# Neighbour search rebuilt: bf16 column codes held in PSUM and a VectorE multiply in place of the TensorE score matmuls

A Trainium2 kernel in raw Bass, reviewed for correctness before it was run.

## The reference

~~~python
import numpy as np
import jax
import jax.numpy as jnp
def _softmax(x, axis=-1):
    return jax.nn.softmax(x, axis=axis)
def _gelu(x):
    return jax.nn.gelu(x, approximate=True)
def _silu(x):
    return jax.nn.silu(x)
def _sigmoid(x):
    return jax.nn.sigmoid(x)
def _layernorm(x, axis=-1, eps=1e-5):
    m = jnp.mean(x, axis=axis, keepdims=True)
    v = jnp.var(x, axis=axis, keepdims=True)
    return (x - m) / jnp.sqrt(v + eps)
def _scatter_add(tgt, idx, src, axis=0):
    return tgt.at[idx].add(src)
def _segment_sum(src, seg, n):
    return jax.ops.segment_sum(src, seg, n)
kernel_name = 'mk_adj_resnorm_d2_adj_256_531f40'
def setup_inputs(seed: int = 0):
    np.random.seed(seed)
    _w = jnp.asarray
    def _rec_inputs():
        import jax
        import jax.numpy as jnp
        _gk = jax.random.key(seed)
        x = -0.0005146 + 1 * jax.random.normal(jax.random.fold_in(_gk, 1), (8, 2048, 256), jnp.float32)
        _a = jax.random.bernoulli(jax.random.fold_in(_gk, 2), 0.00390625, (8, 2048, 2048))
        adj = _a.astype(jnp.int32)
        return x, adj
    x, adj = _rec_inputs()
    def _L0_gnn_setup():
        import jax, jax.numpy as jnp
        import numpy as np
        B, N, C, OUT, S = (4, 2048, 256, 256, 25)
        DENSITY = 0.008
        key = jax.random.key(seed)
        kA, kX, kW = jax.random.split(key, 3)
        A = jax.random.bernoulli(kA, DENSITY, (B, N, N)).astype(jnp.int32)
        X = jax.random.normal(kX, (B, N, C), dtype=jnp.float32)
        W = jax.random.normal(kW, (2 * C, OUT), dtype=jnp.float32) * np.float32(1.0 / np.sqrt(2 * C))
        b = jnp.zeros((OUT,), dtype=jnp.float32)
        return {'A': A, 'X': X, 'W': W, 'b': b}
    _L0_gnn_all = _L0_gnn_setup()
    _L0_gnn_in = {k: v for k, v in _L0_gnn_all.items() if k in ('W', 'b', )}
    del _L0_gnn_all
    def _L1_gnn_setup():
        import jax, jax.numpy as jnp
        import numpy as np
        B, N, IN_F, OUT_F, H, NUM_EDGE_TYPES = (16, 512, 256, 256, 8, 50)
        HEAD_DIM = OUT_F // H
        LN_EPS = 1e-05
        key = jax.random.key(seed)
        ks = jax.random.split(key, 8)
        x = jax.random.normal(ks[0], (B, N, IN_F), dtype=jnp.float32)
        adj = jax.random.randint(ks[1], (B, N, N), 0, 2, dtype=jnp.int32)
        edge_types = jax.random.randint(ks[2], (B, N, N), 0, NUM_EDGE_TYPES, dtype=jnp.int32)
        W = jax.random.normal(ks[3], (IN_F, OUT_F), dtype=jnp.float32) / np.sqrt(IN_F)
        a1 = jax.random.normal(ks[4], (HEAD_DIM,), dtype=jnp.float32) / np.sqrt(HEAD_DIM)
        a2 = jax.random.normal(ks[5], (HEAD_DIM,), dtype=jnp.float32) / np.sqrt(HEAD_DIM)
        edge_emb = jax.random.normal(ks[6], (NUM_EDGE_TYPES, H), dtype=jnp.float32) * 0.02
        edge_emb = edge_emb.at[0].set(0.0)
        ln_gamma = jnp.ones((OUT_F,), dtype=jnp.float32)
        ln_beta = jnp.zeros((OUT_F,), dtype=jnp.float32)
        return {'x': x, 'adj': adj, 'edge_types': edge_types, 'W': W, 'a1': a1, 'a2': a2, 'edge_emb': edge_emb, 'ln_gamma': ln_gamma, 'ln_beta': ln_beta}
    _L1_gnn_all = _L1_gnn_setup()
    _L1_gnn_in = {k: v for k, v in _L1_gnn_all.items() if k in ('W', 'a1', 'a2', 'edge_emb', 'ln_gamma', 'ln_beta', )}
    del _L1_gnn_all
    return {
        "x": x,
        "adj": adj,
        "L0_gnn_W": _L0_gnn_in["W"],
        "L0_gnn_b": _L0_gnn_in["b"],
        "L1_gnn_W": _L1_gnn_in["W"],
        "L1_gnn_a1": _L1_gnn_in["a1"],
        "L1_gnn_a2": _L1_gnn_in["a2"],
        "L1_gnn_edge_emb": _L1_gnn_in["edge_emb"],
        "L1_gnn_ln_gamma": _L1_gnn_in["ln_gamma"],
        "L1_gnn_ln_beta": _L1_gnn_in["ln_beta"],
    }
def reference(x, adj, L0_gnn_W, L0_gnn_b, L1_gnn_W, L1_gnn_a1, L1_gnn_a2, L1_gnn_edge_emb, L1_gnn_ln_gamma, L1_gnn_ln_beta):
    import jax
    import jax.numpy as jnp
    def _L0_gnn_ref(A, X, W, b):
        import jax, jax.numpy as jnp
        import numpy as np
        B, N, C, OUT, S = (4, 2048, 256, 256, 25)
        DENSITY = 0.008
        mask = A != 0
        neg_inf = jnp.float32(-jnp.inf)
        pri = -jnp.arange(N, dtype=jnp.float32)
        scores = jnp.where(mask, pri, neg_inf)
        vals, idx = jax.lax.top_k(scores, S)
        valid = vals > neg_inf
        feats = jax.vmap(lambda x, i: x[i])(X, idx)
        feats = jnp.where(valid[..., None], feats, neg_inf)
        agg = feats.max(axis=2)
        degree = mask.sum(axis=-1)
        agg = jnp.where((degree <= S)[..., None], jnp.maximum(agg, 0.0), agg)
        h = jnp.concatenate([X, agg], axis=-1)
        out = jax.nn.relu(jnp.einsum('bnf,fo->bno', h, W) + b)
        return out
    def _L1_gnn_ref(x, adj, edge_types, W, a1, a2, edge_emb, ln_gamma, ln_beta):
        import jax, jax.numpy as jnp
        import numpy as np
        B, N, IN_F, OUT_F, H, NUM_EDGE_TYPES = (16, 512, 256, 256, 8, 50)
        HEAD_DIM = OUT_F // H
        LN_EPS = 1e-05
        Bx, Nx, _ = x.shape
        Wh = (x @ W).reshape(Bx, Nx, H, HEAD_DIM)
        s1 = jnp.einsum('bnhd,d->bnh', Wh, a1)
        s2 = jnp.einsum('bnhd,d->bnh', Wh, a2)
        e = s1[:, :, None, :] + s2[:, None, :, :] + edge_emb[edge_types]
        e = jnp.where(e > 0, e, 0.2 * e)
        e = jnp.where((adj == 0)[..., None], jnp.float32(-1000000000.0), e)
        alpha = jax.nn.softmax(e, axis=2)
        h = jnp.einsum('bijh,bjhd->bihd', alpha, Wh).reshape(Bx, Nx, OUT_F)
        mu = jnp.mean(h, axis=-1, keepdims=True)
        var = jnp.mean(jnp.square(h - mu), axis=-1, keepdims=True)
        hn = (h - mu) * jax.lax.rsqrt(var + LN_EPS) * ln_gamma + ln_beta
        return jax.nn.elu(hn)
    x = _layernorm(x + _L0_gnn_ref(adj, x, L0_gnn_W, L0_gnn_b), axis=-1)
    x = _layernorm(x + _L1_gnn_ref(x, adj, adj, L1_gnn_W, L1_gnn_a1, L1_gnn_a2, L1_gnn_edge_emb, L1_gnn_ln_gamma, L1_gnn_ln_beta), axis=-1)
    return x
_drawn_inputs = setup_inputs
def setup_inputs(seed=0):
    import zlib
    import numpy as np
    out = dict(_drawn_inputs(seed))
    spreads = {'L0_gnn_b': (0.0, 0.1), 'L1_gnn_ln_gamma': (1.0, 0.2), 'L1_gnn_ln_beta': (0.0, 0.1)}
    factors = {'L1_gnn_edge_emb': 8.0}
    for name, (base, spread) in spreads.items():
        noise = np.random.default_rng([zlib.crc32(name.encode()), seed]).standard_normal(out[name].shape)
        drawn = base * np.exp(spread * noise) if base else spread * noise
        out[name] = jnp.asarray(drawn.astype(out[name].dtype))
    for name, factor in factors.items():
        out[name] = (out[name] * factor).astype(out[name].dtype)
    return out
~~~

## The kernel before

This version passed the check below.

Parts that the change does not touch are left out, as marked.

~~~python
import numpy as np
import concourse.bass as bass
from concourse import mybir
from contextlib import ExitStack
F32 = mybir.dt.float32
BF16 = mybir.dt.bfloat16
I32 = mybir.dt.int32
ALU = mybir.AluOpType
ACT = mybir.ActivationFunctionType
AX = mybir.AxisListType.X
P = 128
B, N, C = 8, 2048, 256
H, DH = 8, 32
T = N // P
TILES = B * T
TOP = 25
WORDS = 32
DCODE = 32
CH = N // 8
CAND = 8 * 8
ROW = C + H
SENT = C + WORDS
MARK = 4096.0
FAR = -1.0e30
LOWEST = -3.0e38
EPS = 1e-5
SLOTS = [24, 13, 12, 11, 10, 10, 9, 9, 8, 8, 7, 7, 6, 6, 5, 4]
WIDEST = max(SLOTS)
FULL = 16
TOPS = 32
PACKED = P // TOPS
GATHERS = [FULL + (SLOTS[0] - FULL) // PACKED] + SLOTS[1:]
LATER = T + 5
AHEAD = T + 6
LAG0 = 4
LAG1 = 4
ROUNDS = TILES + LATER + 3
FLAGS_AT = TILES + 2
RING = 55
X1_KEPT = 38
CONSTS0 = 7
CONSTS = 46
def tile0(i):
    return i // T, i % T
def tile1(j):
    b, w = j // T, j % T
    return b, (w if b == B - 1 else T - 1 - w)
def place_tiles():
    at, order = 0, []
    where, before = {}, {}
    for r in range(TILES + LATER):
        for layer, i in ((0, r), (1, r - LATER)):
            if not 0 <= i < TILES:
                continue
            k = SLOTS[(tile1(i) if layer else tile0(i))[1]]
            if at + k > RING:
                at = 0
            last = [0, 0]
            for la, ib, lo, hi in order:
                if lo < at + k and at < hi:
                    last[la] = max(last[la], ib + 1)
            last[layer] = max(last[layer], i - 3)
            where[layer, i], before[layer, i] = at, tuple(last)
            order.append((layer, i, at, at + k))
            at += k
    return where, before
RING_AT, RING_FREE = place_tiles()
# ... lines 68 to 70 left out
def build(nc, x, adj, w0, b0, w1, a1, a2, emb, gamma, beta, out):
    ctx = ExitStack()
    with ctx:
        def sb(name, shape, dt=F32):
            return ctx.enter_context(nc.sbuf_tensor(name, shape, dt))
        def pb(name, shape):
            return ctx.enter_context(nc.psum_tensor(name, shape, F32))
        def sem(name):
            return ctx.enter_context(nc.semaphore(name))
        sorted_d = nc.dram_tensor("sorted_d", (B * N, SENT), F32).ap()
        table_d = [nc.dram_tensor(f"table_d{b}", (N, ROW), F32).ap() for b in range(B)]
        x_rows = x.rearrange("b n c -> (b n) c")
        adj_rows = adj.rearrange("b n m -> (b n) m")
        out_rows = out.rearrange("b n c -> (b n) c")
        adj_i = [sb(f"adj_i{q}", [P, N], I32) for q in range(2)]
        adj_h = [sb(f"adj_h{q}", [P, N], BF16) for q in range(2)]
        cand = sb("cand", [P, CAND])
        lists = sb("lists", [P, T * WORDS])
        found = sb("found", [P, T])
        lost = sb("lost", [P, T])
        degree = sb("degree", [P, TILES])
        degc = sb("degc", [P, T])
        onehot = sb("onehot", [P, DCODE * T], BF16)
        tot_s = sb("tot_s", [P, 4], BF16)
        rprod = sb("rprod", [P, DCODE * T])
        rank = sb("rank", [P, T])
        rank_i = sb("rank_i", [P, T], I32)
        pay = sb("pay", [P, T * SENT])
        idx_cur = [sb(f"idx_cur{q}", [P, T * WORDS], I32) for q in range(2)]
        idx_loc = [sb(f"idx_loc{q}", [P, T * WORDS], I32) for q in range(3)]
        top_cur = [sb(f"top_cur{q}", [P, 2], I32) for q in range(2)]
        top_loc = [sb(f"top_loc{q}", [P, 2], I32) for q in range(3)]
        own_out = sb("own_out", [P, TILES], I32)
        over = sb("over", [P, B])
        bad = sb("bad", [P, 2 * T])
        bad_t = sb("bad_t", [P, 1])
        flag_in = sb("flag_in", [P, B])
        flag_i = sb("flag_i", [1, B + 1], I32)
        degf = [sb(f"degf{q}", [P, T]) for q in range(3)]
        has = sb("has", [P, 6])
        ring = sb("ring", [P, RING * ROW])
        xs = [sb(f"xs{q}", [P, C]) for q in range(4)]
        agg = [sb(f"agg{q}", [P, C]) for q in range(2)]
# ... lines 114 to 122 left out
        val = [sb(f"val{q}", [P, T * WIDEST]) for q in range(2)]
        e = sb("e", [P, WIDEST * H])
        mx = sb("mx", [P, H])
        su = sb("su", [P, H])
# ... lines 127 to 138 left out
        w1_s = sb("w1_s", [P, 2, ROW + H])
        b0_s = sb("b0_s", [1, C])
        emb_s = sb("emb_s", [P, H])
        a1_s = sb("a1_s", [P, DH])
        a2_s = sb("a2_s", [P, DH])
        gam = sb("gam", [P, C])
        bet = sb("bet", [P, C])
        ident = sb("ident", [P, P])
        ones = sb("ones", [P, P])
        mark_h = sb("mark_h", [P, P], BF16)
        ones_h = sb("ones_h", [P, P], BF16)
        cols_h = sb("cols_h", [64, N], BF16)
        later_h = sb("later_h", [P, 4 * DCODE * T], BF16)
        below_h = sb("below_h", [P, P], BF16)
        c_i = sb("c_i", [P, 2 * DCODE + T + B], I32)
        drev = sb("drev", [P, DCODE])
        kno = sb("kno", [P, DCODE])
        own0 = sb("own0", [P, T])
        slots_c = sb("slots_c", [P, T])
        least_c = sb("least_c", [P, T])
        graph_base = sb("graph_base", [P, B])
        g_heat = ring[:, 0:N]
        g_mask = pay[:, 0:N]
        g_rows = ring[:, N:N + TOP * C]
        g_tab = ring[:, N + TOP * C:N + TOP * C + T * ROW]
        g_x1 = x1k[:, 0:T * C]
        g_value = x1k[:, T * C:T * C + N]
        g_heat_t = adj_i[1][:, :].bitcast(F32)
        g_top = sb("g_top", [P, WORDS])
        g_fill = sb("g_fill", [P, WORDS])
        g_idx = sb("g_idx", [P, WORDS], I32)
        g_deg = sb("g_deg", [P, T])
        g_lone = sb("g_lone", [P, 2])
        g_self = sb("g_self", [P, T * H])
        g_sums = sb("g_sums", [P, H])
        g_peak = sb("g_peak", [P, 1])
        score_p = [pb(f"score_p{h}", [P, N // 2]) for h in range(2)]
        turn_p = pb("turn_p", [P, 2 * C])
        lin_p = pb("lin_p", [P, 2 * C])
        wh_p = pb("wh_p", [P, 2 * C])
        att_p = pb("att_p", [P, 2 * C])
        pr = wh_p[:, ROW + H:ROW + H + WIDEST * H]
        weights_ld = sem("weights_ld")
        consts_done = sem("consts_done")
        weights_done = sem("weights_done")
        adj_ld = [sem(f"adj_ld{q}") for q in range(2)]
        cast_done = sem("cast_done")
        score_ready = sem("score_ready")
        score_used = sem("score_used")
        onehot_ready = sem("onehot_ready")
        tot_ready = sem("tot_ready")
        tot_copied = sem("tot_copied")
        rank_ready = sem("rank_ready")
        rank_used = sem("rank_used")
        pay_ready = sem("pay_ready")
        list_out = sem("list_out")
        pay_ld = sem("pay_ld")
        xs_ld = [sem(f"xs_ld{q}") for q in range(4)]
# ... lines 197 to 259 left out
        g_skipped = sem("g_skipped")
        def need(eng, s, value):
            if value > 0:
                eng.wait_ge(s, value)
# ... lines 264 to 296 left out
        def _(sp):
# ... lines 298 to 301 left out
            def load_idx(g):
# ... lines 303 to 307 left out
                for q in range(PACKED):
                    word = C + FULL + 2 * q
                    sp.dma_start(top_cur[g % 2][TOPS * q:TOPS * (q + 1), :],
                                 sorted_d[g * N:g * N + TOPS, word:word + 2].bitcast(I32)).then_inc(idx_ld, 16)
            def load_pay(g):
                need(sp, list_out, 16 * T * g)
# ... lines 314 to 322 left out
            sp.dma_start(b0_s[:, :], b0.rearrange("(a n) -> a n", a=1)).then_inc(weights_ld, 16)
            sp.dma_start(a1_s[:, :], a1.rearrange("(a n) -> a n", a=1).broadcast_to([P, DH])).then_inc(weights_ld, 16)
            sp.dma_start(a2_s[:, :], a2.rearrange("(a n) -> a n", a=1).broadcast_to([P, DH])).then_inc(weights_ld, 16)
            sp.dma_start(gam[:, :], gamma.rearrange("(a n) -> a n", a=1).broadcast_to([P, C])).then_inc(weights_ld, 16)
            sp.dma_start(bet[:, :], beta.rearrange("(a n) -> a n", a=1).broadcast_to([P, C])).then_inc(weights_ld, 16)
            sp.dma_start(emb_s[:, :], emb[1:2, :].broadcast_to([P, H])).then_inc(weights_ld, 16)
            for n in range(2, 8):
                load_adj(n)
            sp.wait_ge(consts_done, CONSTS)
            load_pay(0)
            for n in range(8, T + 4):
# ... lines 334 to 370 left out
        @block.gpsimd
        def _(pool):
            steps = 0
            def step(last):
                nonlocal steps
                steps += 1
                last.then_inc(consts_done, 1)
                pool.wait_ge(consts_done, steps)
            cols_i = ring[:, 0:N].bitcast(I32)
            step(pool.memset(mark_h[:, :], 0.0))
            step(pool.memset(ones_h[:, :], 1.0))
            step(pool.memset(cols_i[0:64, :], 0))
            step(pool.affine_select(out=mark_h[:, :], in_=mark_h[:, :], compare_op=ALU.not_equal,
                                    fill=MARK, base=0, pattern=[[-1, P]], channel_multiplier=1))
            step(pool.iota(cols_i[0:1, :], pattern=[[-8, N // 8], [0, 8]], base=N, channel_multiplier=0))
            step(pool.iota(cols_i[32:33, :], pattern=[[0, N // 8], [-1, 8]], base=0, channel_multiplier=0))
            step(pool.tensor_copy(cols_h[:, :], cols_i[0:64, :]))
            assert steps == CONSTS0
            step(pool.memset(ident[:, :], 0.0))
            step(pool.memset(ones[:, :], 1.0))
            for u in range(T):
                step(pool.memset(slots_c[:, u:u + 1], float(SLOTS[u] if u else FULL)))
            step(pool.memset(slots_c[0:TOPS, 0:1], float(SLOTS[0])))
            step(pool.memset(least_c[:, :], 0.5))
            step(pool.memset(least_c[:, T - 1:T], -1.0))
            step(pool.memset(later_h[:, :], 1.0))
            step(pool.memset(below_h[:, :], 1.0))
            step(pool.memset(pay[:, :], 0.0))
            step(pool.iota(c_i[:, 0:DCODE], pattern=[[-1, DCODE]], base=DCODE - 1, channel_multiplier=0))
            step(pool.iota(c_i[:, DCODE:2 * DCODE], pattern=[[1, DCODE]], base=0, channel_multiplier=0))
            step(pool.iota(c_i[:, 2 * DCODE:2 * DCODE + T], pattern=[[P, T]], base=0, channel_multiplier=1))
            step(pool.iota(c_i[:, 2 * DCODE + T:2 * DCODE + T + B], pattern=[[N, B]], base=0, channel_multiplier=0))
            step(pool.affine_select(out=ident[:, :], in_=ident[:, :], compare_op=ALU.not_equal,
                                    fill=1.0, base=0, pattern=[[-1, P]], channel_multiplier=1))
            step(pool.tensor_copy(drev[:, :], c_i[:, 0:DCODE]))
            step(pool.tensor_copy(kno[:, :], c_i[:, DCODE:2 * DCODE]))
            step(pool.memset(kno[:, 0:1], -1.0))
            step(pool.tensor_copy(own0[:, :], c_i[:, 2 * DCODE:2 * DCODE + T]))
            step(pool.tensor_copy(graph_base[:, :], c_i[:, 2 * DCODE + T:2 * DCODE + T + B]))
            for c in range(4):
                step(pool.affine_select(out=later_h[:, 512 * c:512 * (c + 1)],
                                        in_=later_h[:, 512 * c:512 * (c + 1)], compare_op=ALU.is_gt,
                                        fill=0.0, base=-P * c, pattern=[[1, 512]], channel_multiplier=-1))
            step(pool.affine_select(out=below_h[:, :], in_=below_h[:, :], compare_op=ALU.is_gt,
                                    fill=0.0, base=0, pattern=[[1, P]], channel_multiplier=-1))
            assert steps == CONSTS
            def scatter_lists(g):
                pool.wait_ge(pay_ready, g + 1)
                pool.wait_ge(pay_ld, 16 * (g + 1))
                for t in range(T):
                    pool.indirect_dma_start(
                        out=sorted_d, out_offset=bass.IndirectOffsetOnAxis(ap=rank_i[:, t:t + 1], axis=0),
                        in_=pay[:, t * SENT:(t + 1) * SENT], in_offset=None,
                        bounds_check=None).then_inc(list_out, 16)
            def gather(layer, i):
                b, u = tile1(i) if layer else tile0(i)
# ... lines 427 to 436 left out
                for k in range(GATHERS[u]):
                    pool.indirect_dma_start(
                        out=to[:, k * width:(k + 1) * width], out_offset=None, in_=source,
                        in_offset=bass.IndirectOffsetOnAxis(ap=idx_at(layer, b, u, k), axis=0),
                        bounds_check=None).then_inc(rows_ld[layer][i % 4], 16)
            def scatter_table(i):
                b, u = tile0(i)
                pool.wait_ge(tab_ready, i + 1)
                pool.indirect_dma_start(
                    out=table_d[b], out_offset=bass.IndirectOffsetOnAxis(ap=idx_at(1, b, u, 30), axis=0),
                    in_=tab[i % 4][:, :], in_offset=None, bounds_check=None).then_inc(tab_out[i % 4], 16)
            def scatter_out(j):
                b, u = tile1(j)
                pool.wait_ge(final_ready, j + 1)
                pool.indirect_dma_start(
                    out=out_rows, out_offset=bass.IndirectOffsetOnAxis(ap=own_out[:, b * T + u:b * T + u + 1], axis=0),
                    in_=res[j % 4][:, :], in_offset=None, bounds_check=None).then_inc(final_out[j % 4], 16)
            gathers = pool.alloc_register("gathers")
            pool.reg_mov(gathers, 0)
# ... lines 456 to 469 left out
            def body(b):
                take(pool, g_go)
                pool.iota(adj_i[1][:, :], pattern=[[-1, N]], base=int(MARK) + N, channel_multiplier=0)
                pool.drain()
                pool.tensor_copy(g_value, adj_i[1][:, :])
                pool.drain()
                pool.sem_inc(g_value_ready, 1)
                with pool.Fori(0, T) as t:
                    take(pool, g_idx_ready)
                    for k in range(TOP):
                        pool.indirect_dma_start(
                            out=g_rows[:, k * C:(k + 1) * C], out_offset=None, in_=x_rows,
                            in_offset=bass.IndirectOffsetOnAxis(ap=g_idx[:, k:k + 1], axis=0),
                            bounds_check=None).then_inc(g_gather, 16)
                    pool.reg_add(gathers, gathers, 16 * TOP)
                    pool.wait_ge(g_gather, gathers)
                    pool.sem_inc(g_rows_ready, 1)
            general(pool, body)
        @block.scalar
        def _(act):
            def cast(n):
                q = n % 2
                act.wait_ge(adj_ld[q], 16 * (n // 2 + 1))
                if n < AHEAD + 3:
                    need(act, score_ready, 2 * n - 2)
                act.activation(adj_h[q][:, :], adj_i[q][:, :], ACT.Copy,
                               accum_out=degree[:, n:n + 1]).then_inc(cast_done, 1)
            def totals(g):
                act.wait_ge(tot_ready, g + 1)
                act.activation(tot_s[:, :], turn_p[:, 0:4], ACT.Copy).then_inc(tot_copied, 1)
            def turn(i):
                act.wait_ge(turned, i + 1)
                act.activation(h_t[:, 0:C], turn_p[:, 0:C], ACT.Copy)
                act.activation(h_t[:, C:2 * C], turn_p[:, C:2 * C], ACT.Relu).then_inc(h_ready, 1)
# ... lines 504 to 510 left out
            def table(i):
                b, u = tile0(i)
                act.wait_ge(wh_ready, i + 1)
                need(act, tab_out[i % 4], 16 * (i // 4))
                act.activation(tab[i % 4][:, :], wh_p[:, 0:ROW], ACT.Copy)
                act.activation(self_s[b % 3][:, u * H:(u + 1) * H], wh_p[:, ROW:ROW + H], ACT.Copy)\
# ... lines 517 to 594 left out
                    act.drain()
                    act.activation(neg[:, :], neg[:, :], ACT.Exp, scale=-1.0)
                    act.drain().then_inc(g_elu, 1)
                    take(act, g_var)
                    act.activation(std[:, 0:1], var[:, 0:1], ACT.Sqrt)
                    act.drain().then_inc(g_std, 1)
            general(act, body)
        @block.tensor
        def _(pe):
            def scores(n):
                q = n % 2
                if n < AHEAD + 3:
                    pe.wait_ge(cast_done, n + 1)
                need(pe, score_used, 2 * n)
                for h in range(2):
                    for c in range(2):
                        o = score_p[h][:, 512 * c:512 * (c + 1)]
                        at = slice(1024 * h + 512 * c, 1024 * h + 512 * (c + 1))
                        pe.matmul(o, mark_h[:, :], adj_h[q][:, at], start=True, stop=False)
                        last = pe.matmul(o, ones_h[0:64, :], cols_h[:, at], start=False, stop=True)
                    last.then_inc(score_ready, 1)
            def totals(g):
                pe.wait_ge(onehot_ready, g + 1)
                for c in range(4):
                    last = pe.matmul(turn_p[:, c:c + 1], onehot[:, P * c:P * (c + 1)], ones_h[:, 0:1],
                                     start=True, stop=True)
                last.then_inc(tot_ready, 1)
            def ranks(g):
                pe.wait_ge(tot_copied, g + 1)
                for c in range(4):
                    pe.matmul(turn_p[:, :], tot_s[:, c:c + 1].broadcast_to([P, P]),
                              later_h[:, 512 * c:512 * (c + 1)], start=(c == 0), stop=False)
                pe.matmul(turn_p[:, :], below_h[:, :], onehot[:, :], start=False, stop=True)\
                    .then_inc(rank_ready, 1)
            def turn(i):
# ... lines 630 to 656 left out
            def mean(b):
                pe.wait_ge(xsum_ready, b + 1)
                for c in range(2):
                    last = pe.matmul(turn_p[:, 0:C], xmean[:, c:c + 1].broadcast_to([P, P]), w1_s[:, c, 0:C],
                                     start=(c == 0), stop=(c == 1))
                last.then_inc(mean_summed, 1)
# ... lines 663 to 665 left out
                pe.wait_ge(weighted, j + 1)
                rows = ring_tile(1, j)
                r3 = rows.rearrange("p (k c) -> p k c", c=ROW)
                for s in range(0, k, 2):
                    n = min(2, k - s)
                    on = P if u or s < FULL else TOPS
                    last = pe.matmul(att_p[:, 0:n * C], ident[0:on, :], r3[0:on, s:s + n, 0:C],
                                     start=(s == 0), stop=(s + 2 >= k))
                last.then_inc(att_ready, 1)
            pe.wait_ge(consts_done, CONSTS0)
            for n in range(T):
                scores(n)
            pe.wait_ge(consts_done, CONSTS)
            totals(0)
            ranks(0)
            for n in range(T, AHEAD + 1):
                scores(n)
            pe.wait_ge(weights_ld, 16 * 8)
            pe.wait_ge(weights_done, 1)
            for r in range(ROUNDS - 1):
                j = r - LATER
                n = r + AHEAD
                if first(r):
                    for g in range(1, B):
                        if (r - 1 + AHEAD) == T * g + T - 1:
                            pe.wait_ge(rank_used, g + 1)
                    if r == 0:
# ... lines 693 to 698 left out
                if first(r):
                    linear(r)
                if first(r - 1):
                    heads(r - 1)
                if first(j) and j % T == 0:
                    mean(j // T)
                sort = first(n) and n % T == T - 1
                if sort:
                    totals(n // T)
                if first(n + 1):
                    scores(n + 1)
                if sort:
                    ranks(n // T)
                if first(j):
                    attend(j)
                if r == FLAGS_AT:
                    pe.wait_ge(flag_put, 1)
                    pe.matmul(turn_p[0:1, 0:B], ones[:, 0:1], flag_in[:, :], start=True, stop=True)\
                        .then_inc(flag_summed, 1)
            def body(b):
                with pe.Fori(0, T) as t:
# ... lines 720 to 726 left out
                    take(pe, g_h)
                    pe.matmul(lin_p[:, 0:C], ones[0:1, :], b0_s[0:1, :], start=True, stop=False)
                    for c in range(4):
                        last = pe.matmul(lin_p[:, 0:C], h_t[:, P * c:P * (c + 1)], w0_s[:, c, :],
                                         start=False, stop=(c == 3))
                    last.then_inc(g_lin, 1)
                    take(pe, g_x1_ready)
# ... lines 734 to 769 left out
        def _(dve):
# ... lines 771 to 773 left out
            def normal(dst, src, j):
                return v.tensor_scalar(dst, src, mv[:, 2 * j:2 * j + 1], rstd[:, j:j + 1],
                                       ALU.subtract, ALU.mult)
            def score_weights():
                dve.wait_ge(weights_ld, 16 * 8)
                settle()
                for a_s, to in ((a2_s, C), (a1_s, ROW)):
                    for c in range(2):
                        prod = rprod[:, C * c:C * (c + 1)].rearrange("p (h d) -> p h d", d=DH)
                        v.tensor_tensor(prod, w1_s[:, c, 0:C].rearrange("p (h d) -> p h d", d=DH),
                                        a_s[:, :].unsqueeze(1).broadcast_to([P, H, DH]), ALU.mult)
                    settle()
                    for c in range(2):
                        prod = rprod[:, C * c:C * (c + 1)].rearrange("p (h d) -> p h d", d=DH)
                        v.tensor_reduce(w1_s[:, c, to:to + H], prod, AX, ALU.add)
                    settle()
                v.drain().then_inc(weights_done, 1)
            def top_lists(src, put, rounds):
                for r in range(rounds):
                    v.max(put(r), src)
                    settle()
                    if r < rounds - 1:
                        v.match_replace(src, put(r), src, 0.0)
                        settle()
            def search(n):
                t = n % T
                settle()
                for h in range(2):
                    dve.wait_ge(score_ready, 2 * n + h + 1)
                    for c in range(4):
                        at = 8 * (4 * h + c)
                        last = v.max(cand[:, at:at + 8], score_p[h][:, CH * c:CH * (c + 1)])
                    last.then_inc(score_used, 1)
                settle()
                top_lists(cand[:, :], lambda r: lists[:, t * WORDS + 8 * r:t * WORDS + 8 * r + 8], WIDEST // 8)
            def rank_a(g):
                l3 = lists[:, :].rearrange("p (t k) -> p t k", k=WORDS)
                f3 = rprod[:, :].rearrange("p (t k) -> p t k", k=WORDS)
                p3 = pay[:, :].bitcast(I32).rearrange("p (t k) -> p t k", k=SENT)[:, :, C:SENT]
                settle()
                v.tensor_scalar(degc[:, :], degree[:, g * T:(g + 1) * T], float(DCODE - 1), None, ALU.min)
                v.tensor_scalar(f3[:, :, 0:WIDEST], l3[:, :, 0:WIDEST], MARK, None, ALU.is_gt)
                settle()
                v.tensor_reduce(found[:, :], f3[:, :, 0:WIDEST], AX, ALU.add)
                v.tensor_tensor(onehot[:, :].rearrange("p (d t) -> p d t", t=T),
                                degc[:, :].unsqueeze(1).broadcast_to([P, DCODE, T]),
                                drev[:, :].unsqueeze(2).broadcast_to([P, DCODE, T]), ALU.is_equal)\
                    .then_inc(onehot_ready, 1)
                settle()
                v.tensor_tensor(lost[:, :], found[:, :], degree[:, g * T:(g + 1) * T], ALU.is_lt)
                v.scalar_tensor_tensor(f3, l3, MARK, l3[:, :, 0:1].broadcast_to([P, T, WORDS]),
                                       ALU.is_le, ALU.mult)
                settle()
                v.scalar_tensor_tensor(lists[:, :], lists[:, :], MARK, lists[:, :], ALU.is_gt, ALU.mult)
                v.tensor_reduce(over[:, g:g + 1], lost[:, :], AX, ALU.max)
                settle()
                v.tensor_tensor(lists[:, :], lists[:, :], rprod[:, :], ALU.add)
                settle()
                v.tensor_scalar(lists[:, :], lists[:, :], -1.0, MARK + N, ALU.mult, ALU.add)
                settle()
                need(dve, list_out, 16 * T * g)
                v.tensor_scalar(p3[:, :, 0:WIDEST], l3[:, :, 0:WIDEST], float(N - 1), float(g * N),
                                ALU.min, ALU.add)
                v.tensor_scalar(p3[:, :, 30], own0[:, :], float(g * N), None, ALU.add)
                v.tensor_copy(p3[:, :, 31], degree[:, g * T:(g + 1) * T])
            def rank_b(g):
                settle()
                dve.wait_ge(rank_ready, g + 1)
                v.tensor_tensor(rprod[:, :], turn_p[:, :], onehot[:, :], ALU.mult).then_inc(rank_used, 1)
                settle()
                v.tensor_reduce(rank[:, :], rprod[:, :].rearrange("p (d t) -> p t d", t=T), AX, ALU.add)
                settle()
                v.tensor_scalar(rank_i[:, :], rank[:, :], float(g * N), None, ALU.add)\
                    .then_inc(pay_ready, 1)
            def check_graph(b):
                q = b % 3
                dve.wait_ge(idx_ld, 16 * (1 + PACKED) * (b + 1))
                words = idx_cur[b % 2][:, :].rearrange("p (u k) -> p u k", k=WORDS)
                v.tensor_copy(degf[q][:, :], words[:, :, 31])
                v.tensor_copy(own_out[:, b * T:(b + 1) * T], words[:, :, 30])
                v.tensor_scalar(idx_loc[q][:, :], idx_cur[b % 2][:, :], float(-b * N), None, ALU.add)
                v.tensor_scalar(top_loc[q][:, :], top_cur[b % 2][:, :], float(-b * N), None, ALU.add)
                settle()
                v.tensor_tensor(bad[:, 0:T], degf[q][:, :], slots_c[:, :], ALU.is_gt)
# ... lines 858 to 888 left out
            def graph_terms(b):
# ... lines 890 to 894 left out
                s3 = self_s[q][:, :].rearrange("p (u h) -> p u h", h=H)
                v.tensor_tensor(s3, s3, emb_s[:, :].unsqueeze(1).broadcast_to([P, T, H]), ALU.add)
                v.tensor_tensor(val[b % 2][:, :].rearrange("p (u k) -> p u k", k=WIDEST),
                                degf[q][:, :].unsqueeze(2).broadcast_to([P, T, WIDEST]),
                                kno[:, 0:WIDEST].unsqueeze(1).broadcast_to([P, T, WIDEST]), ALU.is_gt)
                settle()
            def steps(r):
                i, j, n = r, r - LATER, r + AHEAD
                i1, j1, j2, j3 = r - 1, j - 1, j - 2, j - 3
                t = n % T
                def best(c):
                    at = t * WORDS + 8 * c
                    return lists[:, at:at + 8]
                if r:
                    dve.wait_ge(std_ready, r)
                    v.reciprocal(rstd[:, :], std[:, :])
                if first(j2):
                    v.scalar_tensor_tensor(tz[:, :], att_s[j2 % 2][:, :], mv[:, 2:3], gam[:, :],
                                           ALU.subtract, ALU.mult)
                if first(n):
                    for h in range(2):
                        dve.wait_ge(score_ready, 2 * n + h + 1)
                        for c in range(4):
                            at = 8 * (4 * h + c)
                            last = v.max(cand[:, at:at + 8], score_p[h][:, CH * c:CH * (c + 1)])
                        last.then_inc(score_used, 1)
                settle()
                if first(i1):
                    normal(x1_at(i1), z0[:, :], 0).then_inc(x1_ready, 1)
                if first(j2):
                    v.scalar_tensor_tensor(z2[:, :], tz[:, :], rstd[:, 1:2], bet[:, :],
                                           ALU.mult, ALU.add).then_inc(z2_ready, 1)
                if first(j3):
                    need(dve, final_out[j3 % 4], 16 * (j3 // 4))
                    normal(res[j3 % 4][:, :], y2[:, :], 2).then_inc(final_ready, 1)
                if first(n):
                    v.max(best(0), cand[:, :])
                if r == ROUNDS - 1:
                    return
# ... lines 934 to 942 left out
                if first(n):
                    v.match_replace(cand[:, :], best(0), cand[:, :], 0.0)
                if first(j):
                    dve.wait_ge(rows_ld[1][j % 4], gathered(1, j))
# ... lines 947 to 974 left out
                if first(j1):
# ... lines 976 to 978 left out
                    if u1 == T - 1:
# ... lines 980 to 985 left out
                        v.scalar_tensor_tensor(att_s[j1 % 2][:, :], mean_wh[b1 % 2][:, :],
                                               has[:, 2 * q + 1:2 * q + 2], att_s[j1 % 2][:, :],
                                               ALU.mult, ALU.add)
                if first(j2):
                    dve.wait_ge(elu_ready, j2 + 1)
                    v.scalar_tensor_tensor(y2[:, :], z2[:, :], 0.0, neg[:, :], ALU.max, ALU.add)
                if first(n) or first(j2) or first(j1):
                    settle()
                if first(n) and t == T - 1:
                    rank_a(n // T)
                if first(i):
                    dve.wait_ge(lin_ready, i + 1)
                    v.scalar_tensor_tensor(z0[:, :], lin_p[:, 0:C], 0.0, xs[i % 4][:, :], ALU.max, ALU.add)\
                        .then_inc(z_ready, 1)
                if first(j1):
                    v.bn_stats(stats[:, 6:12], att_s[j1 % 2][:, :])
                if first(j2):
                    b2, u2 = tile1(j2)
                    v.scalar_tensor_tensor(y2[:, :], y2[:, :], -1.0, x1_at(b2 * T + u2), ALU.add, ALU.add)
                settle()
                if first(i):
                    v.bn_stats(stats[:, 0:6], z0[:, :])
                if first(j2):
                    v.bn_stats(stats[:, 12:18], y2[:, :])
                settle()
                for x, there in enumerate((i, j1, j2)):
                    if first(there):
                        v.bn_aggr(mv[:, 2 * x:2 * x + 2], stats[:, 6 * x:6 * x + 6])
                if first(j):
                    p3 = pr[:, 0:k * H].rearrange("p (k h) -> p k h", h=H)
                    g4 = g3[:, :, 0:C].rearrange("p k (h d) -> p k h d", d=DH)
                    dve.wait_ge(exp_ready, j + 1)
                    v.tensor_tensor(p3, p3, val[b % 2][:, u * WIDEST:u * WIDEST + k].unsqueeze(2)
                                    .broadcast_to([P, k, H]), ALU.mult)
                settle()
                v.tensor_scalar(var[:, :], mv[:, :].rearrange("p (j k) -> p j k", k=2)[:, :, 1], EPS, None, ALU.add)\
                    .then_inc(var_ready, 1)
                if first(j):
# ... lines 1024 to 1026 left out
                    settle()
                    v.tensor_tensor(p3, p3, su[:, :].unsqueeze(1).broadcast_to([P, k, H]), ALU.mult)
                    settle()
                    w = k if u else FULL
                    if u == 0:
                        v.tensor_tensor(g4[0:TOPS, FULL:], g4[0:TOPS, FULL:], p3[0:TOPS, FULL:, :].unsqueeze(3)
                                        .broadcast_to([TOPS, k - FULL, H, DH]), ALU.mult)
                        settle()
                    v.tensor_tensor(g4[:, 0:w], g4[:, 0:w], p3[:, 0:w, :].unsqueeze(3)
                                    .broadcast_to([P, w, H, DH]), ALU.mult).then_inc(weighted, 1)
            v.memset(mv[:, :], 1.0)
            v.memset(e[:, FULL * H:], FAR)
            v.memset(lists[:, :], 0.0)
            for n in range(T):
                search(n)
            dve.wait_ge(consts_done, CONSTS)
            rank_a(0)
            rank_b(0)
            score_weights()
            for n in range(T, AHEAD):
                search(n)
            for r in range(ROUNDS):
                j, n = r - LATER, r + AHEAD
                if first(r):
                    if r % T == 0:
                        settle()
                        check_graph(r // T)
                    max_tile(r)
                steps(r)
                if first(n) and n % T == T - 1:
                    rank_b(n // T)
# ... lines 1058 to 1168 left out
_INS = ["x", "adj", "L0_gnn_W", "L0_gnn_b", "L1_gnn_W", "L1_gnn_a1", "L1_gnn_a2",
        "L1_gnn_edge_emb", "L1_gnn_ln_gamma", "L1_gnn_ln_beta"]
def kernel(**inputs):
# ... lines 1172 to 1177 left out
    for name in _INS:
        a = _np.ascontiguousarray(inputs[name])
        arrays[f"in_{name}_dram"] = a
        args.append(nc.dram_tensor(f"in_{name}_dram", a.shape, _mybir.dt.from_np(a.dtype),
                                   kind="ExternalInput").ap())
    out = nc.dram_tensor("out_dram", (B, N, C), _mybir.dt.float32, kind="ExternalOutput").ap()
# ... lines 1184 to 1187 left out
~~~

## The change

The old search used four TensorE matmul pairs per tile to build `4096*adj + (N - c)` in PSUM, and VectorE then took its eight-wide maxima from there. The new version gives each column a positive bf16 number whose bit pattern falls by one per column and keeps the packed row of codes in `score_p[0]`. Each cast adjacency tile is multiplied by it into an SBUF tile `marked`. The column is recovered from the fp32 bits of the winning codes, so TensorE drops out of the search, and one semaphore, `cast_used`, replaces the score pair.

~~~diff
--- before.py
+++ after.py
@@ -20,8 +20,9 @@
 CAND = 8 * 8
 ROW = C + H
 SENT = C + WORDS
 MARK = 4096.0
+FIRST = 143 * P - 1
 FAR = -1.0e30
 LOWEST = -3.0e38
 EPS = 1e-5
 SLOTS = [24, 13, 12, 11, 10, 10, 9, 9, 8, 8, 7, 7, 6, 6, 5, 4]
@@ -37,10 +38,10 @@
 ROUNDS = TILES + LATER + 3
 FLAGS_AT = TILES + 2
 RING = 55
 X1_KEPT = 38
-CONSTS0 = 7
-CONSTS = 46
+CONSTS0 = 2
+CONSTS = 42
 def tile0(i):
     return i // T, i % T
 def tile1(j):
     b, w = j // T, j % T
@@ -83,8 +84,9 @@
         adj_rows = adj.rearrange("b n m -> (b n) m")
         out_rows = out.rearrange("b n c -> (b n) c")
         adj_i = [sb(f"adj_i{q}", [P, N], I32) for q in range(2)]
         adj_h = [sb(f"adj_h{q}", [P, N], BF16) for q in range(2)]
+        marked = sb("marked", [P, N], BF16)
         cand = sb("cand", [P, CAND])
         lists = sb("lists", [P, T * WORDS])
         found = sb("found", [P, T])
         lost = sb("lost", [P, T])
@@ -144,11 +146,9 @@
         gam = sb("gam", [P, C])
         bet = sb("bet", [P, C])
         ident = sb("ident", [P, P])
         ones = sb("ones", [P, P])
-        mark_h = sb("mark_h", [P, P], BF16)
         ones_h = sb("ones_h", [P, P], BF16)
-        cols_h = sb("cols_h", [64, N], BF16)
         later_h = sb("later_h", [P, 4 * DCODE * T], BF16)
         below_h = sb("below_h", [P, P], BF16)
         c_i = sb("c_i", [P, 2 * DCODE + T + B], I32)
         drev = sb("drev", [P, DCODE])
@@ -174,18 +174,18 @@
         g_peak = sb("g_peak", [P, 1])
         score_p = [pb(f"score_p{h}", [P, N // 2]) for h in range(2)]
         turn_p = pb("turn_p", [P, 2 * C])
         lin_p = pb("lin_p", [P, 2 * C])
+        code_p = score_p[0][:, :].bitcast(BF16)
         wh_p = pb("wh_p", [P, 2 * C])
         att_p = pb("att_p", [P, 2 * C])
         pr = wh_p[:, ROW + H:ROW + H + WIDEST * H]
         weights_ld = sem("weights_ld")
         consts_done = sem("consts_done")
         weights_done = sem("weights_done")
         adj_ld = [sem(f"adj_ld{q}") for q in range(2)]
         cast_done = sem("cast_done")
-        score_ready = sem("score_ready")
-        score_used = sem("score_used")
+        cast_used = sem("cast_used")
         onehot_ready = sem("onehot_ready")
         tot_ready = sem("tot_ready")
         tot_copied = sem("tot_copied")
         rank_ready = sem("rank_ready")
@@ -376,19 +376,14 @@
                 steps += 1
                 last.then_inc(consts_done, 1)
                 pool.wait_ge(consts_done, steps)
             cols_i = ring[:, 0:N].bitcast(I32)
-            step(pool.memset(mark_h[:, :], 0.0))
-            step(pool.memset(ones_h[:, :], 1.0))
-            step(pool.memset(cols_i[0:64, :], 0))
-            step(pool.affine_select(out=mark_h[:, :], in_=mark_h[:, :], compare_op=ALU.not_equal,
-                                    fill=MARK, base=0, pattern=[[-1, P]], channel_multiplier=1))
-            step(pool.iota(cols_i[0:1, :], pattern=[[-8, N // 8], [0, 8]], base=N, channel_multiplier=0))
-            step(pool.iota(cols_i[32:33, :], pattern=[[0, N // 8], [-1, 8]], base=0, channel_multiplier=0))
-            step(pool.tensor_copy(cols_h[:, :], cols_i[0:64, :]))
+            step(pool.iota(cols_i, pattern=[[-1, N]], base=FIRST, channel_multiplier=0))
+            step(pool.tensor_scalar(cols_i, cols_i, 65536.0, None, ALU.mult))
             assert steps == CONSTS0
             step(pool.memset(ident[:, :], 0.0))
             step(pool.memset(ones[:, :], 1.0))
+            step(pool.memset(ones_h[:, :], 1.0))
             for u in range(T):
                 step(pool.memset(slots_c[:, u:u + 1], float(SLOTS[u] if u else FULL)))
             step(pool.memset(slots_c[0:TOPS, 0:1], float(SLOTS[0])))
             step(pool.memset(least_c[:, :], 0.5))
@@ -489,10 +484,9 @@
         def _(act):
             def cast(n):
                 q = n % 2
                 act.wait_ge(adj_ld[q], 16 * (n // 2 + 1))
-                if n < AHEAD + 3:
-                    need(act, score_ready, 2 * n - 2)
+                need(act, cast_used, n - 1)
                 act.activation(adj_h[q][:, :], adj_i[q][:, :], ACT.Copy,
                                accum_out=degree[:, n:n + 1]).then_inc(cast_done, 1)
             def totals(g):
                 act.wait_ge(tot_ready, g + 1)
@@ -600,20 +594,8 @@
                     act.drain().then_inc(g_std, 1)
             general(act, body)
         @block.tensor
         def _(pe):
-            def scores(n):
-                q = n % 2
-                if n < AHEAD + 3:
-                    pe.wait_ge(cast_done, n + 1)
-                need(pe, score_used, 2 * n)
-                for h in range(2):
-                    for c in range(2):
-                        o = score_p[h][:, 512 * c:512 * (c + 1)]
-                        at = slice(1024 * h + 512 * c, 1024 * h + 512 * (c + 1))
-                        pe.matmul(o, mark_h[:, :], adj_h[q][:, at], start=True, stop=False)
-                        last = pe.matmul(o, ones_h[0:64, :], cols_h[:, at], start=False, stop=True)
-                    last.then_inc(score_ready, 1)
             def totals(g):
                 pe.wait_ge(onehot_ready, g + 1)
                 for c in range(4):
                     last = pe.matmul(turn_p[:, c:c + 1], onehot[:, P * c:P * (c + 1)], ones_h[:, 0:1],
@@ -671,16 +653,11 @@
                     on = P if u or s < FULL else TOPS
                     last = pe.matmul(att_p[:, 0:n * C], ident[0:on, :], r3[0:on, s:s + n, 0:C],
                                      start=(s == 0), stop=(s + 2 >= k))
                 last.then_inc(att_ready, 1)
-            pe.wait_ge(consts_done, CONSTS0)
-            for n in range(T):
-                scores(n)
             pe.wait_ge(consts_done, CONSTS)
             totals(0)
             ranks(0)
-            for n in range(T, AHEAD + 1):
-                scores(n)
             pe.wait_ge(weights_ld, 16 * 8)
             pe.wait_ge(weights_done, 1)
             for r in range(ROUNDS - 1):
                 j = r - LATER
@@ -704,11 +681,8 @@
                     mean(j // T)
                 sort = first(n) and n % T == T - 1
                 if sort:
                     totals(n // T)
-                if first(n + 1):
-                    scores(n + 1)
-                if sort:
                     ranks(n // T)
                 if first(j):
                     attend(j)
                 if r == FLAGS_AT:
@@ -794,43 +768,45 @@
                     settle()
                     if r < rounds - 1:
                         v.match_replace(src, put(r), src, 0.0)
                         settle()
+            def mark(n):
+                dve.wait_ge(cast_done, n + 1)
+                v.tensor_tensor(marked[:, :], adj_h[n % 2][:, :], code_p, ALU.mult).then_inc(cast_used, 1)
+            def chunks():
+                for c in range(8):
+                    v.max(cand[:, 8 * c:8 * c + 8], marked[:, CH * c:CH * (c + 1)])
             def search(n):
                 t = n % T
                 settle()
-                for h in range(2):
-                    dve.wait_ge(score_ready, 2 * n + h + 1)
-                    for c in range(4):
-                        at = 8 * (4 * h + c)
-                        last = v.max(cand[:, at:at + 8], score_p[h][:, CH * c:CH * (c + 1)])
-                    last.then_inc(score_used, 1)
+                mark(n)
+                settle()
+                chunks()
                 settle()
                 top_lists(cand[:, :], lambda r: lists[:, t * WORDS + 8 * r:t * WORDS + 8 * r + 8], WIDEST // 8)
             def rank_a(g):
                 l3 = lists[:, :].rearrange("p (t k) -> p t k", k=WORDS)
+                bits = lists[:, :].bitcast(I32)
                 f3 = rprod[:, :].rearrange("p (t k) -> p t k", k=WORDS)
                 p3 = pay[:, :].bitcast(I32).rearrange("p (t k) -> p t k", k=SENT)[:, :, C:SENT]
                 settle()
                 v.tensor_scalar(degc[:, :], degree[:, g * T:(g + 1) * T], float(DCODE - 1), None, ALU.min)
-                v.tensor_scalar(f3[:, :, 0:WIDEST], l3[:, :, 0:WIDEST], MARK, None, ALU.is_gt)
+                v.tensor_scalar(f3[:, :, 0:WIDEST], l3[:, :, 0:WIDEST], 0.0, None, ALU.is_gt)
                 settle()
                 v.tensor_reduce(found[:, :], f3[:, :, 0:WIDEST], AX, ALU.add)
                 v.tensor_tensor(onehot[:, :].rearrange("p (d t) -> p d t", t=T),
                                 degc[:, :].unsqueeze(1).broadcast_to([P, DCODE, T]),
                                 drev[:, :].unsqueeze(2).broadcast_to([P, DCODE, T]), ALU.is_equal)\
                     .then_inc(onehot_ready, 1)
                 settle()
                 v.tensor_tensor(lost[:, :], found[:, :], degree[:, g * T:(g + 1) * T], ALU.is_lt)
-                v.scalar_tensor_tensor(f3, l3, MARK, l3[:, :, 0:1].broadcast_to([P, T, WORDS]),
+                v.scalar_tensor_tensor(f3, l3, 0.0, l3[:, :, 0:1].broadcast_to([P, T, WORDS]),
                                        ALU.is_le, ALU.mult)
                 settle()
-                v.scalar_tensor_tensor(lists[:, :], lists[:, :], MARK, lists[:, :], ALU.is_gt, ALU.mult)
                 v.tensor_reduce(over[:, g:g + 1], lost[:, :], AX, ALU.max)
-                settle()
                 v.tensor_tensor(lists[:, :], lists[:, :], rprod[:, :], ALU.add)
                 settle()
-                v.tensor_scalar(lists[:, :], lists[:, :], -1.0, MARK + N, ALU.mult, ALU.add)
+                v.tensor_scalar(lists[:, :], bits, -1.0 / 65536, float(FIRST), ALU.mult, ALU.add)
                 settle()
                 need(dve, list_out, 16 * T * g)
                 v.tensor_scalar(p3[:, :, 0:WIDEST], l3[:, :, 0:WIDEST], float(N - 1), float(g * N),
                                 ALU.min, ALU.add)
@@ -911,14 +887,9 @@
                 if first(j2):
                     v.scalar_tensor_tensor(tz[:, :], att_s[j2 % 2][:, :], mv[:, 2:3], gam[:, :],
                                            ALU.subtract, ALU.mult)
                 if first(n):
-                    for h in range(2):
-                        dve.wait_ge(score_ready, 2 * n + h + 1)
-                        for c in range(4):
-                            at = 8 * (4 * h + c)
-                            last = v.max(cand[:, at:at + 8], score_p[h][:, CH * c:CH * (c + 1)])
-                        last.then_inc(score_used, 1)
+                    chunks()
                 settle()
                 if first(i1):
                     normal(x1_at(i1), z0[:, :], 0).then_inc(x1_ready, 1)
                 if first(j2):
@@ -1006,8 +977,10 @@
                 if first(i):
                     v.bn_stats(stats[:, 0:6], z0[:, :])
                 if first(j2):
                     v.bn_stats(stats[:, 12:18], y2[:, :])
+                if first(n + 1):
+                    mark(n + 1)
                 settle()
                 for x, there in enumerate((i, j1, j2)):
                     if first(there):
                         v.bn_aggr(mv[:, 2 * x:2 * x + 2], stats[:, 6 * x:6 * x + 6])
@@ -1036,16 +1009,22 @@
                                     .broadcast_to([P, w, H, DH]), ALU.mult).then_inc(weighted, 1)
             v.memset(mv[:, :], 1.0)
             v.memset(e[:, FULL * H:], FAR)
             v.memset(lists[:, :], 0.0)
+            dve.wait_ge(consts_done, CONSTS0)
+            v.tensor_copy(marked[:, :], ring[:, 0:N])
+            settle()
+            v.tensor_copy(score_p[0][:, :], marked[:, :].bitcast(F32))
             for n in range(T):
                 search(n)
             dve.wait_ge(consts_done, CONSTS)
             rank_a(0)
             rank_b(0)
             score_weights()
             for n in range(T, AHEAD):
                 search(n)
+            mark(AHEAD)
+            settle()
             for r in range(ROUNDS):
                 j, n = r - LATER, r + AHEAD
                 if first(r):
                     if r % T == 0:
~~~

## The check

The check is the build for the chip, then a run in the instruction-level simulator with its race detector on. The run must end, and the outputs must be finite and agree with the reference within bounds. The ways it can end:

A. it passes
B. a data race: two accesses to the same memory (SBUF, PSUM or DRAM) that nothing orders, a PSUM bank conflict among them
C. a semaphore race: a wait that different increments can meet, or an increment or clear that is not ordered with a wait and can change what the wait sees
D. deadlock or hang: instructions wait on each other for ever, whether the build finds the cycle, the simulator stops, or the run times out
E. NaN or inf turns up in an output or on the way
F. wrong values: finite, but they differ from the reference by more than the check allows
G. a read of memory that was never written or still holds another tile's data, or an access out of bounds
H. the build refuses the kernel: no space, an operand or instruction that the hardware rules do not allow, or a check of the builder such as low-precision accumulation
I. the chip stops the program with an error

## The review, before the run

**Codes.** `FIRST` is 143*128-1 = 18303 = 0x477F. The last column's code is 18303-2047 = 16256 = 0x3F80, which is 1.0. All 2048 patterns are distinct, positive, normal bf16 values that fall with the column. The GpSimd multiply by 65536 peaks at 1,199,505,408, below 2^31. It is exact in fp32 because the code has 15 bits. The fp32-to-bf16 copy into `marked` drops only zero bits. The fp32 copy into `score_p[0]` moves pairs whose high half lies between 0x3F80 and 0x477E, so there is no NaN or denormal. The PSUM write is 4-byte.

**Multiply.** `mark` has one PSUM input and one SBUF input. The PSUM page in the Trainium skill allows VectorE one PSUM tensor input and reads of any dtype. The product is 0 or the exact code.

**Decode.** List entries are zero or a code, so dropping the `is_gt ... mult` clean-up is sound. Zeros receive the row's first code through `rprod`. `bits * (-1/65536) + FIRST` is exact and gives c. An empty row gives 18303, clipped to 2047 by the `min`; the old 4096 clipped to the same value. Words 24 to 31 hold stale but finite numbers, and only `0:WIDEST` is consumed. Repeated zeros in `max` and `match_replace` do no harm.

**`adj_h`.** ACT writes it and VectorE reads it. `need(act, cast_used, n - 1)` means marks 0..n-2 are done, which is the last reader of that buffer. Marks run once each: 0..AHEAD-1 in `search`, then `mark(AHEAD)`, then `mark(n + 1)` from round 0. The total is 128. `dve.wait_ge(cast_done, n + 1)` covers the read and also orders `degree`.

**`marked` and `cand`.** There is one `marked` buffer, used only by VectorE. `chunks()` reads it at the top of a round and `mark(n + 1)` overwrites it near the end, with `settle()` calls between. Another `settle()` precedes the next round's reads. The prologue also settles between copy, PSUM copy, mark and chunks.

**`ring` as scratch.** VectorE now reads it after `consts_done >= 2`. The first gather needs lists scattered after `pay_ready`, raised in `rank_b(0)`, so the read comes first.

**PSUM.** No main-loop TensorE or ScalarE instruction shown touches the banks of `score_p[0]` any more. `turn(0)` reuses `turn_p` after `ranks(0)`. `weights_done`, raised after `rank_b(0)`, still orders that reuse without the score matmuls.

**Counts.** 39 later constants plus the moved `ones_h` memset make 40, and 2 + 40 = 42. `ones_h` is first used after `CONSTS`. SBUF gains 4 KiB for `marked` and loses 4 KiB plus 256 B for `cols_h` and `mark_h`.

**Deadlock.** This is the least trusted place, because the ACT round loop is not shown. Before `totals(0)`, ACT can reach at most `cast(17)`. That needs mark 15, which is inside `search(15)`, ahead of `rank_a(0)`; the old limit was the same.

In the loop, the old code had no explicit cast wait for n >= AHEAD+3. So `cast(r+AHEAD+1)` must already precede an ACT signal that TensorE takes before its round-r scores. That points to `h_ready(r)`, which `lin_ready` and hence round r's mark already depend on.

In the other direction, the old code let ACT overwrite `adj_h` with no explicit wait for those same n. `cast(r+AHEAD+2)` therefore most likely follows `turn(r)`. It needs only the mark of round r-1, and `turn(r)` already requires VectorE to have passed that round. No cycle appears.

**Transitive ordering.** The removed score semaphores could have been ordering other buffers. Rounds 105 to 127 already ran without scores while `turn`, `linear`, `heads` and `attend` continued. In early rounds `lin_ready`, `h_ready` and `weights_done` give the order.

**Remaining doubt.** The size-changing `bitcast`, the two-bank VectorE access, and `max` from bf16 into fp32 are new forms in the search. No stated rule forbids them.

Chances: A 85%, B 4%, C 1%, D 3%, E 0.5%, F 3%, G 1%, H 2%, I 0.5%.

Forecast: A

## The result

The version passed the check. It also gave the right result on a Trainium2 chip.

## Why

**The column codes stay ordinary numbers.** `FIRST = 143 * P - 1` is 18303, or 0x477F. Column c carries pattern 18303 - c, so column 2047 carries 16256, or 0x3F80, which is 1.0. All patterns are distinct, positive and normal, and they fall with the column, so `v.max` returns the lowest columns first, as the reference's `top_k` does. Had the range reached 0x7F80, the infinity times a zero of the adjacency would have given NaN.

**The PSUM copy preserves the bits.** `v.tensor_copy(score_p[0][:, :], marked[:, :].bitcast(F32))` writes 4-byte words whose high halves lie between 0x3F80 and 0x477E, so each word is a normal fp32. A bf16 output there would have been a narrow write, which the PSUM page of the Trainium skill restricts. That form was not run. `mark` then reads PSUM as bf16, as one input beside one from SBUF.

**The decode is exact.** `bits` is the code times 65536. A code has 15 bits, so its conversion to fp32 and `-1.0 / 65536` with `float(FIRST)` lose nothing. The thresholds had to move too. Code 17792 is 4096.0, at column 511, so a leftover `MARK` comparison would have rejected columns 511 to 2047 (not run). Zero entries get the row's first code from `rprod`. An empty row decodes to 18303, and `ALU.min` with `float(N - 1)` clips it.

**`adj_h` has one reader with a direct handshake.** `need(act, cast_used, n - 1)` holds cast n until marks 0 to n-2 are done, and mark n-2 is the last use of that half. In the other direction, `dve.wait_ge(cast_done, n + 1)` precedes each mark and also covers `degree`. The marks number 22 in `search`, one `mark(AHEAD)`, and 105 in rounds 0 to 104, which makes 128. A bound one lower would have let a cast overwrite the half that mark n-2 may still be reading.

**`marked` needs only one buffer.** The top of round r reads tile r + AHEAD, which the previous round marked, or `mark(AHEAD)` before round 0. `mark(n + 1)` stands after several `settle()` calls that follow `chunks()`, and another `settle()` follows it. Placing the mark before `chunks()` would have destroyed the tile about to be searched.

**`ring` and `turn_p` keep their order.** VectorE reads the scratch codes after `dve.wait_ge(consts_done, CONSTS0)`. It raises the first `pay_ready` only later, in `rank_b(0)`, and gathered rows depend on the lists scattered after that. The gather's own waits are left out above. For `turn_p`, TensorE's `pe.wait_ge(weights_done, 1)` stands before its round loop, and VectorE runs `score_weights()` after `rank_b(0)`. So the first ranks are read before `turn_p` is written again, even without the score matmuls in between.

**The prologue has no cycle.** In `search(n)`, VectorE waits for cast n, and ScalarE's cast n waits for mark n-2, an earlier step. `cast(18)` would need mark 16, which VectorE reaches only after `rank_b(0)`. The old wait on `score_ready` set the same limit.

**Not settled.** ScalarE's order of calls is left out, so that freedom from deadlock in the rounds, and the place of its `totals(0)` before `cast(18)`, rest on the finished runs rather than on a trace. No earlier try or reduced run is shown. The adjacency holds only 0 and 1, and other values were not run.

## On a chip

By itself a simulator pass leaves open whether the silicon reads a packed bf16 row out of two PSUM banks as the simulator does. The skill pages report bf16 reads of PSUM measured on trn2 and say that one instruction may read several banks. The right result on a Trainium2 chip closes the point for the case that was run.

## The review in hindsight

The forecast was right. Two steps decided it. One worked the code range out from 0x3F80 to 0x477F and followed it through the copy, the multiply and the decode. The other was the `adj_h` step: "`need(act, cast_used, n - 1)` means marks 0..n-2 are done, which is the last reader of that buffer." The count of 128 marks and the recount of `CONSTS` to 42 also hold. The step that `weights_done` "still orders that reuse without the score matmuls" closed the less obvious risk, an order that the deleted matmuls might have supplied.

One small flaw: "the two-bank VectorE access" was left as an open doubt under "No stated rule forbids them". For the read, the Trainium skill's page of advanced details says outright that one instruction may read several PSUM banks. For the write, its SBUF page reports float32 PSUM writes by VectorE whose second block is in the next bank, measured on trn2.

The in-loop deadlock argument used "points to" and "most likely" about lines left out above. It was fairly marked as inference. The finished run shows that nothing deadlocked, not that the inferred order is the real one.

## What to carry to other kernels

When a producer and its semaphores are removed, list every buffer whose order they might have carried by the way, and find the wait that carries it now, as `weights_done` does for the first reuse of `turn_p`. When values are re-encoded as bit patterns, work out both ends of the range and follow them through each cast, view and integer conversion, then recheck every threshold written for the old encoding. Data kept packed in PSUM should be written there as 4-byte words: the Trainium skill allows narrow reads from VectorE but restricts narrow writes.
